# A change to a kernel

A Trainium2 kernel in raw Bass. Each change is traced through the code before it is run; then its result is given, and at the end why.

## The inputs

The reference program's inputs, by name, type and shape:

~~~text
L0_attn_x: float32 [1, 2048, 128]
L0_attn_Wq: float32 [16, 128]
L0_attn_bq: float32 [16]
L0_attn_Wk: float32 [16, 128]
L0_attn_bk: float32 [16]
L0_attn_Wv: float32 [128, 128]
L0_attn_bv: float32 [128]
L0_attn_gamma: float32 [1]
L0_ffn_gate_w: float32 [128, 64]
L0_ffn_gate_bias: float32 [64]
L0_ffn_all_gate_proj: float32 [64, 128, 96]
L0_ffn_all_up_proj: float32 [64, 128, 96]
L0_ffn_all_down_proj: float32 [64, 96, 128]
L0_ffn_sh_gate: float32 [128, 192]
L0_ffn_sh_up: float32 [128, 192]
L0_ffn_sh_down: float32 [192, 128]
L1_attn_W_off: float32 [128, 64]
L1_attn_b_off: float32 [64]
L1_attn_W_attn: float32 [128, 32]
L1_attn_b_attn: float32 [32]
L1_attn_W_out: float32 [128, 128]
L1_attn_b_out: float32 [128]
L1_ffn_gate_w: float32 [8, 128]
L1_ffn_gate_up_proj: float32 [8, 1024, 128]
L1_ffn_down_proj: float32 [8, 128, 512]
~~~

## The kernel

This version passes the check below. Parts that the changes do not touch are left out, as marked.

~~~python
import math
from contextlib import ExitStack
import concourse.bass as bass
import numpy as np
from concourse import mybir
P = 128
T = 2048
NT = T // P
BANK = 512
CH = 512
NC = T // CH
H = 8
DQK, DV = 2, 16
G = 2
HG = H // G
KROWS = 9 * DQK
KSC = KROWS + 3
EPS = 1e-5
E0, TOP0, SCALE0 = 64, 6, 2.5
E1, TOP1 = 8, 2
HP, PT = 32, 4
H0, SH = 96, 192
TILES0 = (T * TOP0 + E0 * (P - 1)) // P
PAIRS0 = (TILES0 + 1) // 2
BLOCKS0 = E0 * T // P
NXP = 6
NYP = 4
I1 = 512
ROUND = 1.5 * 2.0 ** 23
XW = P + 1 + E1
# ... lines 31 to 36 stand in the diff
PF_COLS = [("vx", P), ("vy", P), ("rows", 2 * P)]
PB_COLS = [("ud", 2 * P), ("selq", 2 * P), ("selk", 4 * P)]
def columns(cols):
    at, out = 0, {}
    for name, n in cols:
        out[name] = (at, at + n)
        at += n
    return out, at
FC, NF = columns(F32_COLS)
BC, NB = columns(BF_COLS)
PFC, NPF = columns(PF_COLS)
PBC, NPB = columns(PB_COLS)
DIRS = 32
PARTS = 3 * 2 * H * DQK
HIGH_PARTS, MIDDLE_PARTS = (1, 2, 4, 6), (3, 5, 7, 8)
def constants():
    c = {}
    p = np.arange(P)
    c["ident"] = c["identb"] = np.eye(P)
# ... lines 56 to 89 left out
    selw, sela, selb = np.zeros((P, 2, P)), np.zeros((P, 2, P)), np.zeros((P, 4, P))
    for m in range(2):
        selw[64 + 16 * m + p // 8, m, p] = 1
# ... lines 93 to 95 left out
    c["selw"], c["sela"], c["selb"] = selw.reshape(P, -1), sela.reshape(P, -1), selb.reshape(P, -1)
# ... lines 97 to 108 left out
def build(nc, a, out):
# ... lines 110 to 118 left out
    with ctx:
        def sb(name, shape, dt=f32, stack=ctx):
            return stack.enter_context(nc.sbuf_tensor(name, shape, dt))
        sems = {}
        def sem(name):
            if name not in sems:
                sems[name] = ctx.enter_context(nc.semaphore(name))
            return sems[name]
        CF = sb("CF", [P, NF])
        CB = sb("CB", [P, NB], bf16)
        X = sb("X", [P, NT, P])
# ... lines 130 to 157 left out
        slot0 = sb("slot0", [P, NT, TOP0], i32)
        slotc = sb("slotc", [P, NT, TOP0], i32)
        og = sb("og", [P, 16])
        wtok = sb("wtok", [P, NT, TOP0])
        PS = ctx.enter_context(nc.psum_tensor("PS", [P, 8 * BANK], f32))
        def cf(name, lo=0, hi=None):
            s, e = FC[name]
            return CF[:, s + lo:(s + hi if hi else e)]
# ... lines 166 to 174 left out
        def bank(b, n=1):
            return PS[:, b * BANK:(b + n) * BANK]
# ... lines 177 to 225 left out
        GB = sb("GB", [P, NT, TOP0, P], f32, home)
        home.close()
        low = ExitStack()
        sb("unused1", [P, 27488], f32, low)
        W1D = sb("W1D", [P, E1, I1 // P, P], f32, low)
        W1GU = sb("W1GU", [P, E1, 2 * I1], f32, low)
        low.close()
        lk = ExitStack()
        sb("unused2", [P, E0 * 2 * H0], f32, lk)
        OL = sb("OL", [P, 4, 2 * HP], f32, lk)
        TS = sb("TS", [P, NT, 3 * HP], f32, lk)
        ix = [sb(f"ix{i}", [P, 4, HP], f32, lk) for i in range(4)]
        lmax = sb("lmax", [P, 4, 8], f32, lk)
        TI = sb("TI", [2 * HP, T], bf16, lk)
        TW = sb("TW", [3 * HP, T], f32, lk)
        OH = [sb(f"OH{i}", [P, CH], f32, lk) for i in range(4)]
        WE = [sb(f"WE{i}", [P, CH], f32, lk) for i in range(2)]
        AW = [sb(f"AW{i}", [P, CH], f32, lk) for i in range(2)]
        PR = [sb(f"PR{i}", [P, CH], f32, lk) for i in range(2)]
# ... lines 245 to 251 stand in the diff
        key1 = sb("key1", [P, 4, E1], f32, lk)
        mask1 = sb("mask1", [P, 4, E1], f32, lk)
        MB = sb("MB", [P, NT, E1], bf16, lk)
        top1 = sb("top1", [P, 4, 8], f32, lk)
        rmax1 = sb("rmax1", [P, 4], f32, lk)
        root_off = sb("root_off", [P, 4], f32, lk)
        passed = sb("passed", [P, E1, NT], f32, lk)
        prod = sb("prod", [P, E1, E1], f32, lk)
        ntile = sb("ntile", [P, E1], f32, lk)
        upto = sb("upto", [P, E1], f32, lk)
        over = sb("over", [P, TILES1, 1 + E1], f32, lk)
        onehot = sb("onehot", [P, TILES1, E1], f32, lk)
        below1 = sb("below1", [1, TILES1, E1], f32, lk)
        tilef = sb("tilef", [1, 3, TILES1], f32, lk)
        tiles1 = sb("tiles1", [1, 2, TILES1], i32, lk)
        slot = sb("slot", [P, NT, TOP1], i32, lk)
        lk.close()
# ... lines 269 to 284 left out
        IN_FLIGHT = 3
# ... lines 286 to 301 left out
            c, g, half = ROUNDS[rnd]
            return rnd, c, g, half, n, hp
        def place_of(u):
            return u - ROUND_START[UNITS[u][0]]
        ACT_RELUS = (14, 25, 27, 31)
        LATE_RELUS = (18, 21, 25)
        def routing_place(u):
            rnd, c, g, half, n, hp = pair_of(u)
            if c >= 1 and half is None and g == 0:
                return place_of(u)
            return u - ROUND_START[HALVES] if half == 0 else -1
        def late_place(u):
            return u - ROUND_START[HALVES + 2] if pair_of(u)[3] == 1 else -1
        def sums_at(rnd):
            c, g, half = ROUNDS[rnd]
            return (6 + rnd % 2) * BANK if half is None else 6 * BANK + g * HALF
        def relu_on_act(u):
# ... lines 319 to 324 stand in the diff
            at = (2 * row + side) * P + i
            return nc.values_load_multi_w_load_instructions(
                table[0:1, at:at + n], engines=(engine,), min_val=0, max_val=top,
                skip_runtime_bounds_check_because="DVE bounds every number of the table to the blocks and experts there are")[1]
        @block.sync
        def _(sp):
            def load(dst, src, name="loaded"):
                sp.dma_start(dst, src).then_inc(sem(name), 16)
            def rows_in(q):
                load(X[:, 4 * q:4 * q + 4, :], a["x"][q * CH:(q + 1) * CH, :].rearrange("(t p) c -> p t c", p=P), f"rows_in{q}")
            rows_in(0)
            rows_in(2)
            load(CF[:, 0:P], a["consts"][:, 0:P], "qkv_loaded")
            load(wqk[:, :], a["wqk"], "qkv_loaded")
            load(bqk[:, :], a["bqk"], "qkv_loaded")
            load(wvt[:, :], a["wvt"], "qkv_loaded")
            load(bvb[:, :], a["bv"].partition_broadcast(P), "qkv_loaded")
# ... lines 342 to 396 left out
            sp.wait_ge(sem("scattered0"), 16 * NT * TOP0)
# ... lines 398 to 430 left out
        def _(pe):
            mm = nc.tensor.matmul
            ident = cf("ident")
            def turned(q):
                pe.wait_ge(sem("xn_ready"), q + 1)
                for t in range(4 * q, 4 * q + 4):
                    last = nc.tensor.transpose(PS[:, t * P:(t + 1) * P], XN[:, t, 0:P], ident)
# ... lines 438 to 446 left out
            def extents(c):
# ... lines 448 to 452 left out
                for g in range(G):
                    last = mm(bank(2 * (c % 2) + g), cp("ud", g)[0:PARTS, :], SPL[0:PARTS, c * CH:(c + 1) * CH], start=True, stop=True)
                last.then_inc(sem("extent_psum"), 1)
            def spread(n):
# ... lines 457 to 464 left out
                mm(bank(4 + n % 4), lhs, rhs, start=True, stop=True).then_inc(sem("spread"), 1)
# ... lines 466 to 506 left out
            for c in range(NC):
                mm(bank(4 + c), cb("identb"), QS[1][:, c * CH:(c + 1) * CH], start=True, stop=False, skip_group_check=True)
            pe.wait_ge(sem("bound_ready"), 4)
            for c in range(2, NC):
                mm(bank(c), cb("identb"), QS[0][:, c * CH:(c + 1) * CH], start=True, stop=False, skip_group_check=True)
            pe.wait_ge(sem("single_ready"), MR_READY)
            for g in range(G):
                for t in range(NT):
                    last = mm(PS[:, 4 * g * BANK + t * P:4 * g * BANK + (t + 1) * P], MR[:, g, t, :], cb("identb"),
                              start=(g == 0 and t < NT // 2), stop=True, skip_group_check=True)
                last.then_inc(sem("mrows_psum"), 1)
            def heads_of(u):
                rnd, c, g, half, n, hp = pair_of(u)
                for h in ((hp,) if half is None else range(2)):
                    for k in range(2):
                        r = slice(64 * k, 64 * k + 64)
                        o = bank(2 * (u % 3) + k)
# ... lines 524 to 528 left out
            def scores(u):
# ... lines 530 to 532 left out
                for o, keys, r, x, first in heads_of(u):
                    last = mm(o, keys, QS[g][r, x], start=first, stop=True, skip_group_check=not first)
                last.then_inc(sem("scores_done"), 1)
            def shifted(u):
# ... lines 537 to 541 left out
                for o, keys, r, x, first in heads_of(u):
                    last = mm(o, keys, QM[g][r, x], start=False, stop=True, skip_group_check=True)
                last.then_inc(sem("logits_done"), 1)
            def values(u):
# ... lines 546 to 553 left out
                for j in range(HG):
                    last = mm(PS[32 * j:32 * j + 32, at:at + HALF], VS[:, n, g * HG + j, :],
                              PB[u // 2 % 3][:, 2 * (j % 2) + j // 2, q], start=(n == 0 and hp == 0), stop=(n == NT - 1),
                              skip_group_check=True)
                last.then_inc(sem("values_done"), 1)
            def sums_turned(p, b):
# ... lines 560 to 565 left out
                for tt in range(2):
                    for g in range(G):
                        x = slice((2 * (p % 2) + tt) * P, (2 * (p % 2) + tt + 1) * P)
                        last = nc.tensor.transpose(PS[:, b * BANK + (2 * tt + g) * P:b * BANK + (2 * tt + g + 1) * P],
                                                   OT[g][:, x], ident)
                last.then_inc(sem("o_psum"), 1)
            def rows_turned(s, b):
# ... lines 573 to 575 left out
                for i in range(n):
                    last = nc.tensor.transpose(PS[:, b * BANK + i * P:b * BANK + (i + 1) * P], XN[:, t0 + i, 0:P], ident)
# ... lines 578 to 585 left out
            def counts0(s, b):
# ... lines 587 to 590 left out
                mm(o, cb("before"), chosen[:, t0:t0 + n, :].rearrange("p t e -> p (t e)"), start=True, stop=False,
                   skip_group_check=True)
                for i in range(n - 1):
                    mm(o[:, (i + 1) * E0:].rearrange("p (t e) -> p t e", e=E0), cb("onesb"),
                       chosen[:, t0 + i, :].unsqueeze(1).to_broadcast([P, n - 1 - i, E0]), start=False, stop=False,
                       skip_group_check=True)
                last = mm(o.rearrange("p (t e) -> p t e", e=E0), cb("onesb"), earlier[:, :].unsqueeze(1).to_broadcast([P, n, E0]),
                          start=False, stop=True, skip_group_check=True)
# ... lines 599 to 641 left out
            for t in range(2):
                mm(totals, cb("onesb"), chosen[:, NT - 2 + t, :], start=(t == 0), stop=False, skip_group_check=True)
            mm(totals, cb("onesb"), earlier[:, :], start=False, stop=True, skip_group_check=True).then_inc(sem("single_psum"), 1)
            pe.wait_ge(sem("single_ready"), TABLE_COLS)
            for k in range(2):
                for h in range(2):
                    last = mm(PS[0:1, 2 * BANK + (2 * k + h) * P:2 * BANK + (2 * k + h + 1) * P], tcol[:, k, h:h + 1], ident,
                              start=True, stop=True)
            last.then_inc(sem("table_psum"), 1)
            def pair_turned(i):
# ... lines 652 to 654 left out
                for k in range(2):
                    last = nc.tensor.transpose(PS[:, (i % 2) * BANK + k * P:(i % 2) * BANK + (k + 1) * P], XP[i % NXP][:, k, :], ident)
# ... lines 657 to 689 left out
                    pair_turned(i + 3)
                pair_down(i)
            def shared(q):
                x = slice(q * CH, (q + 1) * CH)
                for i in range(2):
                    u = 2 * q + i
                    if u >= 2:
                        pe.wait_ge(sem("shared_hidden"), u - 1)
                    for k, b, name in ((0, i, "shared_gate"), (1, 2 + i, "shared_up")):
                        mm(bank(b)[0:H0, :], wshg[:, k * SH + i * H0:k * SH + (i + 1) * H0], XT[:, x], start=True,
                           stop=True).then_inc(sem(name), 1)
            def shared_down(q):
                pe.wait_ge(sem("shared_hidden"), 2 * q + 2)
                if q >= 2:
                    pe.wait_ge(sem("shared_added"), q - 1)
                for t in range(4):
                    o = bank(4 + q % 2)[:, t * P:(t + 1) * P]
# ... lines 707 to 715 stand in the diff
            def chunk_turned(n, name, q, b):
                pe.wait_ge(sem(name), q + 1)
                if n >= 2:
                    pe.wait_ge(sem("rows_out"), n - 1)
                for i in range(4):
                    last = nc.tensor.transpose(PS[:, b * BANK + i * P:b * BANK + (i + 1) * P], XN[:, 4 * q + i, 0:P], ident)
                last.then_inc(sem("rows_turned"), 1)
            def offsets(q):
                pe.wait_ge(sem("rows_out"), TURN_OF_LOOKUP[q] + 1)
                if q >= 1:
                    pe.wait_ge(sem("ol_taken"), q)
                    pe.wait_ge(sem("filled_act"), 2 * q)
                for i in range(4):
                    last = mm(PS[:, BANK + i * 64:BANK + (i + 1) * 64], XT[:, (4 * q + i) * P:(4 * q + i + 1) * P], wol[:, :],
                              start=True, stop=True)
                last.then_inc(sem("ol_psum"), 1)
            def router1(q):
# ... lines 733 to 738 left out
            def counts1(q):
# ... lines 740 to 742 left out
                for t in range(4 * q):
                    mm(o, cb("onesb"), MB[:, t, :].unsqueeze(1).to_broadcast([P, 4, E1]), start=(t == 0), stop=False,
                       skip_group_check=True)
                pe.wait_ge(sem("chosen1"), q + 1)
                mm(o, cb("before"), MB[:, 4 * q:4 * q + 4, :], start=(q == 0), stop=False, skip_group_check=True)
                for i in range(3):
                    last = mm(o[:, i + 1:4, :], cb("onesb"), MB[:, 4 * q + i, :].unsqueeze(1).to_broadcast([P, 3 - i, E1]),
                              start=False, stop=(i == 2), skip_group_check=True)
                last.then_inc(sem("counts1_psum"), 1)
                if q == NC - 1:
                    for t in range(NT):
                        last = mm(totals1, cb("onesb"), MB[:, t, :], start=(t == 0), stop=(t == NT - 1), skip_group_check=True)
                    last.then_inc(sem("single_psum"), 1)
            def tables():
                pe.wait_ge(sem("single_ready"), DX_READY)
                mm(PS[:, 7 * BANK:7 * BANK + P], cf("ones"), wout[:, :], start=True, stop=True)
                mm(PS[:, 7 * BANK + P:7 * BANK + P + 8], cf("selx"), dx[:, :], start=True, stop=True).then_inc(sem("single_psum"), 1)
            def weights_turned(q):
                pe.wait_ge(sem("ts_ready"), q + 1)
                if q >= 1:
                    pe.wait_ge(sem("rows_out"), TURN_OF_ROUTER[q - 1] + 1)
                for i in range(4):
                    last = nc.tensor.transpose(PS[0:96, 2 * BANK + i * P:2 * BANK + (i + 1) * P], TS[:, 4 * q + i, :], ident)
                last.then_inc(sem("ts_psum"), 1)
            FILLS = [("b", 0), ("b", 1), ("b", 2), ("w", 0), ("b", 3), ("w", 1), ("a", 0), ("r", 0), ("a", 1), ("r", 1)]
            def fills(q):
                x = slice(q * CH, (q + 1) * CH)
                pe.wait_ge(sem("ti_ready"), 2 * q + 1)
                for kind, i in FILLS:
                    if q == NC - 1 and (kind, i) == ("r", 0):
# ... lines 773 to 781 stand in the diff
                        if i == 3:
                            pe.wait_ge(sem("filled_dve"), 9 * q + 1)
                        last = mm(bank(3 + i % 3), cb("selb")[0:32, i * P:(i + 1) * P], TI[0:32, x], start=True, stop=True)
                    elif kind == "a":
                        pe.wait_ge(sem("filled_dve"), 9 * q + 2 + i)
                        last = mm(bank(4 + i), cb("sela")[32:64, i * P:(i + 1) * P], TI[32:64, x], start=True, stop=True)
# ... lines 788 to 793 stand in the diff
                    last.then_inc(sem("fill_psum"), 1)
            def lookup(q):
                if q >= 1:
                    pe.wait_ge(sem("counts1_out"), q)
                pe.wait_ge(sem("filled_dve"), 9 * q + 9)
                for i in range(4):
                    o = PS[:, 7 * BANK + i:7 * BANK + i + 1]
                    last = mm(o, PR[0][:, i * P:(i + 1) * P], cf("ones", 0, 1), start=True, stop=True, skip_group_check=True)
                last.then_inc(sem("lookup_psum"), 1)
            for q in range(NC - 1):
                if q >= 1:
                    chunk_turned(TURN_OF_ROUTER[q - 1], "xn3_ready", q - 1, 2)
                chunk_turned(TURN_OF_LOOKUP[q], "xn2_ready", q, 0)
# ... lines 807 to 819 stand in the diff
            router1(NC - 2)
            pe.wait_ge(sem("filled_act"), 2 * NC - 2)
            spare_products(8)
            weights_turned(NC - 1)
            fills(NC - 1)
            lookup(NC - 1)
            pe.wait_ge(sem("filled_act"), 2 * NC)
            spare_products(10)
            chunk_turned(TURN_OF_ROUTER[NC - 1], "xn3_ready", NC - 1, 2)
            router1(NC - 1)
            counts1(NC - 1)
            def slots_turned(j):
                pe.wait_ge(sem(f"xg_loaded{j % NXG}"), 16 * (j // NXG + 1))
                if j >= 2:
                    pe.wait_ge(sem("turned_out"), j - 1)
                nc.tensor.transpose(PS[:, (j % 2) * BANK:(j % 2) * BANK + P], XG[j % NXG][:, 0:P], ident).then_inc(sem("turned"), 1)
            def gate_up(j):
                pe.wait_ge(sem("turned_out"), j + 1)
# ... lines 838 to 870 left out
        def _(act):
            A = nc.scalar.activation
# ... lines 873 to 877 left out
            def norm_out(q):
                act.wait_ge(sem("xt_psum"), q + 1)
                nc.scalar.copy(XT[:, q * CH:(q + 1) * CH], bank(q)).then_inc(sem("xt_ready"), 1)
            def high_part(c):
                x = slice(c * CH, (c + 1) * CH)
                act.wait_ge(sem("f_ready"), c + 1)
                nc.scalar.copy(TB[0][:, x], F[:, x]).then_inc(sem("part_ready"), 1)
            def middle_part(c):
                x = slice(c * CH, (c + 1) * CH)
                act.wait_ge(sem("rest1_ready"), c + 1)
                nc.scalar.copy(TB[1][:, x], F[:, x]).then_inc(sem("part_ready"), 1)
            def norm0_act(q):
                act.wait_ge(sem("xn_ready"), q)
                act.wait_ge(sem("norm_terms"), SHIFT_AT[q])
                for t in range(4 * q, 4 * q + 4):
                    last = A(XN[:, t, 0:P], X[:, t, :], ACT.Identity, bias=shift[:, t:t + 1], scale=rstd[:, t:t + 1])
                last.then_inc(sem("xn_ready"), 1)
            def values_out(c):
# ... lines 896 to 898 left out
                nc.scalar.copy(VS[:, 4 * c:4 * c + 4, :, 0:DV], bank(c).rearrange("p (t h d) -> p t h d", h=H, d=DV)).then_inc(
# ... lines 900 to 918 left out
            for n in range(24):
# ... lines 920 to 924 left out
                nc.scalar.copy(o[:, c * CH:(c + 1) * CH], bank(4 + n % 4)).then_inc(sem("copied"), 1)
            act.wait_ge(sem("mrows_psum"), 1)
            nc.scalar.copy(QM[0][:, T // 2:], bank(2, 2)).then_inc(sem("copied"), 1)
            act.wait_ge(sem("mrows_psum"), 2)
            nc.scalar.copy(QM[1][:, 0:T // 2], bank(4, 2)).then_inc(sem("copied"), 1)
            nc.scalar.copy(QM[1][:, T // 2:], bank(6, 2)).then_inc(sem("copied"), 1)
            def sums_out(rnd):
# ... lines 932 to 936 left out
                nc.scalar.copy(OT[g][:, x], PS[:, sums_at(rnd):sums_at(rnd) + x.stop - x.start]).then_inc(sem("sums_taken"), 1)
            def rows_out(s, b):
                t0, n = SUBS[s]
                act.wait_ge(sem("xt_psum"), NC + s + 1)
                nc.scalar.copy(XT[:, t0 * P:(t0 + n) * P], bank(b)[:, 0:n * P]).then_inc(sem("xt_ready"), 1)
            def gates0_out(s, b):
                act.wait_ge(sem("gates0_psum"), s + 1)
                A(sc[:, tiles_of(s), :], PS[:, b * BANK:b * BANK + SUBS[s][1] * E0].rearrange("p (t e) -> p t e", e=E0), ACT.Exp,
                  scale=-1.0).then_inc(sem("gates0_out"), 1)
            for u in range(N_PAIRS):
                rnd, c, g, half, n, hp = pair_of(u)
                r = place_of(u)
                if u + 1 < N_PAIRS and relu_on_act(u + 1):
                    act.wait_ge(sem("scores_done"), u + 2)
                    A(pair_banks(u + 1), pair_banks(u + 1), ACT.Relu, scale=4.0).then_inc(sem("act_relu_done"), 1)
# ... lines 952 to 954 left out
                if half is None:
                    A(PB[u // 2 % 3][:, 2 * hp:2 * hp + 2, :], pair_banks(u).rearrange("p (j q) -> p j q", j=2),
                      ACT.Exp).then_inc(sem("exp_done"), 1)
                else:
                    A(PB[u // 2 % 3][:, :, (u % 2) * HALF:(u % 2 + 1) * HALF].rearrange("p (h k) q -> p k h q", h=2),
# ... lines 960 to 973 left out
            def pair_out(i):
# ... lines 975 to 977 left out
                nc.scalar.copy(YP[i % NYP][:, :, :], PS[:, (6 + i % 2) * BANK:(6 + i % 2) * BANK + 2 * P].rearrange(
# ... lines 979 to 983 left out
                    blocks = numbers(mybir.EngineType.Activation, 1, 1, i, 4, BLOCKS0)
                if i >= NXP:
                    act.wait_ge(sem("pair_turned"), i - NXP + 1)
                act.dma_start(XP[i % NXP][:, 1, :], slots0_dram[ds(blocks[i % 4], 1)].squeeze(0)).then_inc(
                    sem(f"xp_loaded{i % NXP}"), 16)
            act.wait_ge(sem("table_ready"), 1)
            act.wait_ge(sem("scattered0"), 16 * NT * TOP0)
            for i in range(NXP):
                odd_in(i)
            for i in range(PAIRS0):
                act.wait_ge(sem("pair_gates"), i + 1)
                if i >= 2:
                    act.wait_ge(sem("pair_hidden"), i - 1)
                A(SP2[i % 2][:, 0:2 * P], PS[0:H0, (2 + i % 2) * BANK:(2 + i % 2) * BANK + 2 * P], ACT.Silu).then_inc(
                    sem("pair_silu"), 1)
                if i + NXP < PAIRS0:
                    odd_in(i + NXP)
# ... lines 1001 to 1007 stand in the diff
                A(SHS[u % 2], bank(u % 2)[0:H0, :], ACT.Silu).then_inc(sem("shared_silu"), 1)
            def chunk_out(n, q, b):
                act.wait_ge(sem("rows_turned"), n + 1)
                nc.scalar.copy(XT[:, q * CH:(q + 1) * CH], bank(b)).then_inc(sem("rows_out"), 1)
            table_turn = iter(range(1, 12))
            def table_ahead(function):
                A(epsc[:, next(table_turn):][:, :1], epsc[:, 0:1], function)
            def deviation(name, q):
                t = slice(4 * q, 4 * q + 4)
                act.wait_ge(sem(name), q + 1)
                A(rstd[:, t], moments[:, t, 1], ACT.Sqrt, bias=epsc[:, 0:1]).then_inc(sem("deviations"), 1)
            def router1_exp(q):
                t = slice(4 * q, 4 * q + 4)
                act.wait_ge(sem("router1_ready"), q + 1)
                A(pr1[:, t, :], pr1[:, t, :], ACT.Exp).then_inc(sem("scores1_ready"), 1)
            def lookup_exp(q):
                t = slice(4 * q, 4 * q + 4)
                act.wait_ge(sem("logits_ready"), q + 1)
                A(TS[:, t, 64:96], TS[:, t, 64:96], ACT.Exp).then_inc(sem("exps_ready"), 1)
            def lookup_out(q):
                x = slice(q * CH, (q + 1) * CH)
                act.wait_ge(sem("ts_psum"), q + 1)
                nc.scalar.copy(TI[:, x], PS[0:64, 2 * BANK:3 * BANK]).then_inc(sem("ti_ready"), 1)
                nc.scalar.copy(TW[64:96, x], PS[64:96, 2 * BANK:3 * BANK]).then_inc(sem("ti_ready"), 1)
                for m in range(2):
# ... lines 1033 to 1039 stand in the diff
                    deviation("moments3", q - 1)
                deviation("moments2", q)
                table_ahead(ACT.Exp)
                if q >= 1:
                    chunk_out(TURN_OF_ROUTER[q - 1], q - 1, 2)
                chunk_out(TURN_OF_LOOKUP[q], q, 0)
# ... lines 1046 to 1052 stand in the diff
            table_ahead(ACT.Exp)
            chunk_out(TURN_OF_LOOKUP[NC - 1], NC - 1, 0)
            chunk_out(TURN_OF_ROUTER[NC - 2], NC - 2, 2)
            lookup_exp(NC - 1)
            router1_exp(NC - 2)
            lookup_out(NC - 1)
            table_ahead(ACT.Sqrt)
            deviation("moments3", NC - 1)
            table_ahead(ACT.Exp)
            chunk_out(TURN_OF_ROUTER[NC - 1], NC - 1, 2)
            router1_exp(NC - 1)
            def weights_placed(j):
                expert = act.value_load(tiles1[0:1, 0, j:j + 1], min_val=0, max_val=E1 - 1)
                if j >= 2:
                    act.wait_ge(sem("up_done"), j - 1)
                nc.scalar.copy(WB[j % 2][:, :], W1GU[:, ds(expert, 1), :].squeeze(1)).then_inc(sem("w_placed"), 1)
            act.wait_ge(sem("w1_loaded"), 32 * E1)
            act.wait_ge(sem("experts_known"), 1)
            weights_placed(0)
            weights_placed(1)
            for j in range(TILES1):
# ... lines 1074 to 1076 left out
                A(SG[j % 2][:, :], bank(2 + 2 * (j % 2)), ACT.Silu).then_inc(sem("gate_silu"), 1)
# ... lines 1078 to 1080 left out
        def _(pool):
# ... lines 1082 to 1145 left out
            def chunk_scatter(s, first, last, pace):
# ... lines 1147 to 1149 left out
                for n in range(first, last):
                    t, k = SUBS[s][0] + n // TOP0, n % TOP0
# ... lines 1152 to 1162 left out
            for s in range(NC - 1):
# ... lines 1164 to 1168 left out
                if s < NC - 2:
                    chunk_scatter(s, 0, 4 * TOP0, 4)
# ... lines 1171 to 1181 left out
            chunk_scatter(3, 8, 2 * TOP0, None)
            chunk_scatter(4, 0, 2 * TOP0, None)
# ... lines 1184 to 1200 left out
            def gathers(q, first, last):
                for n in range(first, last):
                    t, k = 4 * q + n // TOP0, n % TOP0
                    g = TOP0 * t + k
                    if g >= IN_FLIGHT:
                        pool.wait_ge(sem(f"gathered{g % IN_FLIGHT}"), 16 * (g // IN_FLIGHT))
                    gp.indirect_dma_start(GB[:, t, k, :], None, y0_dram.rearrange("b p d -> (b p) d"),
                                          bass.IndirectOffsetOnAxis(ap=slotc[:, t, k:k + 1], axis=0)).then_inc(
                                              sem(f"gathered{g % IN_FLIGHT}"), 16)
# ... lines 1210 to 1217 left out
            gathers(0, 0, 4 * TOP0)
            for q in range(1, NC):
                gathers(q, 0, TOP0)
                gathers(q, TOP0, 4 * TOP0)
# ... lines 1222 to 1236 left out
        def _(dve):
            v = nc.vector
            TS_, TT, STT = v.tensor_scalar, v.tensor_tensor, v.scalar_tensor_tensor
# ... lines 1240 to 1245 left out
            def step(ins):
                dve.wait_ge(sem("dve_step"), marked(ins))
# ... lines 1248 to 1272 left out
            v.tensor_copy(padrow[:, P:P + 1].bitcast(i32), cf("tok", NT, NT + 1)).then_inc(sem("pad_ready"), 1)
# ... lines 1274 to 1278 left out
            def rest(c):
                x = slice(c * CH, (c + 1) * CH)
                dve.wait_ge(sem("part_ready"), HIGH_PARTS[c])
                STT(F[:, x], TB[0][:, x], cf("psel")[0:PARTS, 0:1], F[:, x], ALU.mult, ALU.add).then_inc(sem("rest1_ready"), 1)
            def split(c):
                x = slice(c * CH, (c + 1) * CH)
                dve.wait_ge(sem("part_ready"), MIDDLE_PARTS[c])
                STT(SPL[0:PARTS, x], TB[1][:, x], cf("psel")[0:PARTS, 1:2], F[:, x], ALU.mult, ALU.add).then_inc(
# ... lines 1287 to 1299 left out
            for c in range(NC):
                dve.wait_ge(sem("extent_psum"), c + 1)
                v.reduce_max(ext[:, :, c], bank(2 * (c % 2), 2).rearrange("p (g k) -> p g k", g=G), AX.X).then_inc(
# ... lines 1303 to 1307 left out
            v.tensor_copy(XN[:, :, P:P + 1].bitcast(i32), cf("tok", 0, NT).unsqueeze(2)).then_inc(sem("rows_ready"), 1)
            dve.wait_ge(sem("single_psum"), CORNERS_PSUM)
            step(v.tensor_copy(vtb[:, :], PS[:, 0:G * P]))
            step(STT(vtx[:, :], vtb[:, :], cf("ksel")[:, 0:1], PS[:, 0:G * P], ALU.mult, ALU.add))
            step(v.tensor_copy(vtb[:, :], vtx[:, :]))
            STT(VV[:, :], vtb[:, :], cf("ksel")[:, 1:2], vtx[:, :], ALU.mult, ALU.add).then_inc(sem("single_ready"), 1)
            bound, above, rest = (small[:, i, :] for i in range(3))
            for i in range(4):
                dve.wait_ge(sem("bound_psum"), i + 1)
                v.reduce_max(bound[:, i * 32:(i + 1) * 32],
                             bank(2 * (i % 2), 2).rearrange("p (a b) -> p a b", b=DIRS), AX.X).then_inc(sem("bound_ready"), 1)
            dve.wait_ge(sem("bound_ready"), 4)
            step(STT(above, bound, 5.0, bound, ALU.mult, ALU.max))
# ... lines 1321 to 1328 left out
            TT(QM[0][:, 0:T // 2], bank(0, 2), QS[0][:, 0:T // 2], ALU.add).then_inc(sem("single_ready"), 1)
            def sums_scaled(p, b):
# ... lines 1331 to 1333 left out
                o = bank(b).rearrange("p (a b) -> p a b", b=32)
                step(v.reciprocal(og[:, :], o[:, :, DV]))
                STT(TQ[:, (p % 2) * 2 * P:(p % 2 + 1) * 2 * P].rearrange("p (a b) -> p a b", b=DV), o[:, :, 0:DV], gam[:, 0:1],
# ... lines 1337 to 1350 left out
            def chunk_choose(s):
# ... lines 1352 to 1356 left out
                step(v.memset(top8[:, 0:n, TOP0:8], -3e38))
# ... lines 1358 to 1361 left out
            def chunk_slots(s, b):
# ... lines 1363 to 1365 left out
                TT(keyed[:, t, :], PS[:, b * BANK:b * BANK + n * E0].rearrange("p (t e) -> p t e", e=E0),
                   cf("base0").unsqueeze(1).to_broadcast([P, n, E0]), ALU.add).then_inc(sem("counts0_out"), 1)
# ... lines 1368 to 1372 left out
                TS_(slot0[:, t, :], tops[:, t, 0:TOP0], -1.0, None, ALU.add).then_inc(sem("slots0_ready"), 1)
# ... lines 1374 to 1425 left out
            def tiles_counted():
# ... lines 1427 to 1429 left out
                step(TT(passed0[:, :, :], PS[:, 0:E0].unsqueeze(2).to_broadcast([P, E0, NT]),
                        cf("k16").unsqueeze(1).to_broadcast([P, E0, NT]), ALU.is_gt))
# ... lines 1432 to 1435 left out
            def table_columns():
                jno = cf("jno")
# ... lines 1438 to 1444 left out
                step(STT(tcol[:, 1, :], tcol[:, 2, :], float(T // P), tcol[:, 4, :], ALU.mult, ALU.add))
                TS_(tcol[:, 1, :], tcol[:, 1, :], float(BLOCKS0), None, ALU.min).then_inc(sem("single_ready"), 1)
            def rows_found():
                step(STT(delta[:, :], scan[0][:, E0 - 1:2 * E0 - 1], float(P), cf("base0"), ALU.mult, ALU.subtract))
                step(STT(keyed[:, :, :], keyed[:, :, :], 1.0, delta[:, :].unsqueeze(1).to_broadcast([P, NT, E0]), ALU.add, ALU.add))
# ... lines 1450 to 1453 left out
                TS_(slotc[:, :, :], tops[:, :, 0:TOP0], -1.0, None, ALU.add).then_inc(sem("slotc_ready"), 1)
# ... lines 1455 to 1464 left out
            match = chosen[:, :, :].rearrange("p t e -> p (t e)").bitcast(f32)[:, 0:TOP0 * E0].rearrange("p (k e) -> p k e", e=E0)
            MATCHES = 3 * NT + 5
            match_mark = 0
            def weights_matched(n):
# ... lines 1469 to 1472 left out
                if n < 3 * NT:
                    if part == 0:
                        ins = TT(match, keyed[:, t, :].unsqueeze(1).to_broadcast([P, TOP0, E0]),
                                 tops[:, t, 0:TOP0].unsqueeze(2).to_broadcast([P, TOP0, E0]), ALU.is_equal)
                    elif part == 1:
                        ins = TT(match, match, sc[:, t, :].unsqueeze(1).to_broadcast([P, TOP0, E0]), ALU.mult)
                    else:
                        ins = v.reduce_sum(wtok[:, t, :], match, AX.X)
                elif n == 3 * NT:
                    ins = v.reduce_sum(rsum0[:, :], wtok[:, :, :], AX.X)
# ... lines 1483 to 1488 left out
                else:
                    ins = TT(wtok[:, :, :], wtok[:, :, :], rsum0[:, :].unsqueeze(2).to_broadcast([P, NT, TOP0]), ALU.mult)
# ... lines 1491 to 1500 left out
                if i + 3 < PAIRS0:
                    pair_turned_out(i + 3)
                if 2 <= i < 2 + MATCHES:
                    weights_matched(i - 2)
            dve.wait_ge(sem("dve_step"), match_mark)
            dve.wait_ge(sem("pair_down"), PAIRS0)
            def shared_hidden(q):
                for i in range(2):
                    u = 2 * q + i
                    dve.wait_ge(sem("shared_silu"), u + 1)
                    dve.wait_ge(sem("shared_up"), u + 1)
                    if u >= 2:
                        dve.wait_ge(sem("shared_down"), u // 2)
                    TT(SHH[i], bank(2 + i)[0:H0, :], SHS[i], ALU.mult).then_inc(sem("shared_hidden"), 1)
            def shared_added(q):
                dve.wait_ge(sem("shared_down"), q + 1)
                TT(X[:, 4 * q:4 * q + 4, :], X[:, 4 * q:4 * q + 4, :], bank(4 + q % 2).rearrange("p (t c) -> p t c", c=P),
# ... lines 1518 to 1527 stand in the diff
                    last = v.bn_aggr(moments[:, t, :], stats[:, t, :])
                last.then_inc(sem(name), 1)
            def scaled(n, q, name):
                t = slice(4 * q, 4 * q + 4)
                dve.wait_ge(sem("deviations"), n + 1)
                step(v.reciprocal(rstd[:, t], rstd[:, t]))
                step(STT(root_off[:, :], rstd[:, t], -0.5, rstd[:, t], ALU.mult, ALU.mult))
                step(STT(root_off[:, :], moments[:, t, 1], EPS, root_off[:, :], ALU.add, ALU.mult))
                step(STT(rstd[:, t], root_off[:, :], 1.5, rstd[:, t], ALU.add, ALU.mult))
                for t in range(4 * q, 4 * q + 4):
                    last = TS_(XN[:, t, 0:P], X[:, t, :], moments[:, t, 0:1], rstd[:, t:t + 1], ALU.subtract, ALU.mult)
                last.then_inc(sem(name), 1)
            def lookup_index(q):
                t = slice(4 * q, 4 * q + 4)
                if q == 0:
                    dve.wait_ge(sem("rows_out"), 1)
                    TS_(dx[:, :], cf("amask"), XT[:, 0:1], None, ALU.mult).then_inc(sem("single_ready"), 1)
# ... lines 1545 to 1553 left out
                step(STT(mag, off, -1.0, off, ALU.mult, ALU.max))
# ... lines 1555 to 1557 left out
                step(STT(adj, idx, ROUND, mag, ALU.subtract, ALU.is_gt))
                step(STT(mag, idx, ROUND, adj, ALU.subtract, ALU.subtract))
# ... lines 1560 to 1570 left out
                STT(TS[:, t, 0:32], TS[:, t, 32:64], -16.0, idx, ALU.mult, ALU.add).then_inc(sem("ts_ready"), 1)
            def lookup_tables():
                dve.wait_ge(sem("single_psum"), TABLES_PSUM)
                v.tensor_copy(cw[:, :], PS[:, 7 * BANK:7 * BANK + P])
                TT(BD[:, :].rearrange("p (h q) -> p h q", q=8), PS[:, 7 * BANK + P:7 * BANK + P + 8].unsqueeze(1).to_broadcast([P, 8, 8]),
                   cf("bdmask").rearrange("p (h q) -> p h q", q=8), ALU.mult).then_inc(sem("single_ready"), 1)
            def filled(q, between=None):
                t = slice(4 * q, 4 * q + 4)
                for d in range(4):
                    dve.wait_ge(sem("fill_psum"), 8 * q + d + 1)
                    TS_(OH[d][:, :], bank(3 + d % 3), cf("bval"), None, ALU.is_equal).then_inc(sem("filled_dve"), 1)
                for i in range(2):
                    dve.wait_ge(sem("fill_psum"), 8 * q + 5 + 2 * i)
                    dve.wait_ge(sem("filled_act"), 2 * q + i + 1)
                    STT(AW[i][:, :], bank(4 + i), cf("aval"), WE[i][:, :], ALU.is_equal, ALU.mult).then_inc(sem("filled_dve"), 1)
                    if i == 0 and between is not None:
                        between()
                TT(X[:, t, :], X[:, t, :], boutb[:, :].unsqueeze(1).to_broadcast([P, 4, P]), ALU.add).then_inc(sem("x_biased"), 1)
                for i in range(2):
                    dve.wait_ge(sem("fill_psum"), 8 * q + 6 + 2 * i)
                    dve.wait_ge(sem("filled_dve"), 9 * q + 5 + i)
                    TT(PR[i][:, :], bank(2 * i), AW[i][:, :], ALU.mult).then_inc(sem("filled_dve"), 1)
                dve.wait_ge(sem("filled_dve"), 9 * q + 8)
                TT(PR[0][:, :], PR[0][:, :], PR[1][:, :], ALU.add).then_inc(sem("filled_dve"), 1)
            def looked_up(q):
                t = slice(4 * q, 4 * q + 4)
                dve.wait_ge(sem("lookup_psum"), q + 1)
                dve.wait_ge(sem("x_biased"), q + 1)
                for i in range(4):
                    last = STT(X[:, 4 * q + i, :], cw[:, :], PS[:, 7 * BANK + i:7 * BANK + i + 1], X[:, 4 * q + i, :], ALU.mult, ALU.add)
                last.then_inc(sem("x_lookup"), 1)
                dve.wait_ge(sem("x_lookup"), q + 1)
                for i in range(4 * q, 4 * q + 4):
                    last = v.bn_stats(stats[:, i, :], X[:, i, :])
                step(last)
# ... lines 1606 to 1628 left out
            def router1_slots(q):
                t = slice(4 * q, 4 * q + 4)
                dve.wait_ge(sem("counts1_psum"), q + 1)
                TT(key1[:, :, :], PS[:, 7 * BANK + 64:7 * BANK + 64 + 4 * E1].rearrange("p (t e) -> p t e", e=E1),
                   cf("base0", 0, E1).unsqueeze(1).to_broadcast([P, 4, E1]), ALU.add).then_inc(sem("counts1_out"), 1)
# ... lines 1634 to 1643 left out
            for i in range(4):
                combined(0, i)
                if i < 2:
                    shared_hidden(2 + i)
                    shared_added(2 + i)
            moments_of(0, "moments2")
            step(v.memset(over[:, :, 0:1], 1.0))
            for q in range(NC - 1):
                if q >= 1:
                    scaled(TURN_OF_ROUTER[q - 1], q - 1, "xn3_ready")
                scaled(TURN_OF_LOOKUP[q], q, "xn2_ready")
                if q >= 1:
                    router1_logits(q - 1)
                combined(q + 1, 0)
                if q >= 1:
                    router1_chosen(q - 1)
                lookup_index(q)
                if q >= 1:
                    router1_slots(q - 1)
# ... lines 1663 to 1681 stand in the diff
            router1_logits(NC - 2)
            router1_chosen(NC - 2)
            filled(NC - 1, lambda: router1_slots(NC - 2))
            looked_up(NC - 1)
            moments_of(NC - 1, "moments3")
            scaled(TURN_OF_ROUTER[NC - 1], NC - 1, "xn3_ready")
            router1_logits(NC - 1)
            router1_chosen(NC - 1)
            router1_slots(NC - 1)
            dve.wait_ge(sem("single_psum"), TOTALS1)
            step(TT(passed[:, :, :], PS[:, 5 * BANK:5 * BANK + E1].unsqueeze(2).to_broadcast([P, E1, NT]),
                    cf("k16").unsqueeze(1).to_broadcast([P, E1, NT]), ALU.is_gt))
            step(v.reduce_sum(ntile[:, :], passed[:, :, :], AX.X))
            step(TT(prod[:, :, :], ntile[:, :].unsqueeze(1).to_broadcast([P, E1, E1]),
                    cf("tri").rearrange("p (a b) -> p a b", b=E1), ALU.mult))
            step(v.reduce_sum(upto[:, :], prod[:, :, :], AX.X))
            tileno = cf("tileno")
# ... lines 1699 to 1704 left out
            step(STT(tilef[:, 2, :], tilef[:, 0, :], float(NT), tilef[:, 1, :], ALU.mult, ALU.add))
# ... lines 1706 to 1722 left out
            for j in range(TILES1):
# ... lines 1724 to 1729 left out
                TT(HT[j % 2][:, :], bank(3 + 2 * (j % 2)), SG[j % 2][:, :], ALU.mult).then_inc(sem("hidden_done"), 1)
# ... lines 1731 to 1744 left out
def _layout(i):
# ... lines 1746 to 1749 left out
    for part in range(3):
        for n, w, b, scale in ((0, "L0_attn_Wk", "L0_attn_bk", 1.0), (1, "L0_attn_Wq", "L0_attn_bq", 0.2 / math.sqrt(DQK))):
            r = slice((2 * part + n) * H * DQK, (2 * part + n + 1) * H * DQK)
            wqk[:, r], bqk[r, 0], bqk[r, 1] = f[w].T, f[b], scale
# ... lines 1754 to 1780 left out
~~~

## The check

Each version is built for the chip and then run in the instruction-level simulator with its race detector on. The run must end, and the outputs must be finite and agree with the reference within bounds. A version can fail by a data race, a semaphore race, a deadlock, NaN or inf, wrong values, a read of memory that it has not written, or a refusal by the build. The simulator fills memory that was never written with NaN and refuses most reads of bytes that still belong to an earlier tile.

## Change 1, to the kernel above

~~~diff
--- before.py
+++ after.py
@@ -31,6 +31,7 @@
 TILES1 = (T * TOP1 + E1 * (P - 1)) // P
 BLOCKS1 = E1 * T // P
 NXG = 7
+NDG = 5
 F32_COLS = [("ident", P), ("ksel", 2), ("psel", 2), ("bval", 1), ("aval", 1), ("selx", P), ("amask", 8),
             ("bdmask", 64), ("ones", P), ("selw", 2 * P), ("k16", NT), ("tri", E1 * E1), ("tileno", TILES1), ("tok", NT + 1), ("base0", E0), ("jno", 2)]
 BF_COLS = [("identb", P), ("selb", 4 * P), ("sela", 2 * P), ("before", P), ("onesb", P)]
@@ -245,7 +246,7 @@
         SHS, SHH = ([OH[2 * k + i][0:H0, :] for i in range(2)] for k in range(2))
         dx = sb("dx", [P, 8], f32, lk)
         BD = sb("BD", [P, P // 2], f32, lk)
-        routed = sb("routed", [P, P], f32, lk)
+        DG = sb("DG", [P, NDG, TOP0, P], f32, lk)
         cw = sb("cw", [P, P], f32, lk)
         pr1 = sb("pr1", [P, NT, E1], f32, lk)
         pm1 = sb("pm1", [P, 4, E1], f32, lk)
@@ -319,6 +320,8 @@
             return routing_place(u) in ACT_RELUS or late_place(u) in LATE_RELUS
         def relus(u, on_act):
             return sum(relu_on_act(w) == on_act for w in range(u + 1))
+        def routed_sums():
+            return PS[:, 6 * BANK:6 * BANK + P]
         def pair_banks(u):
             return bank(2 * (u % 3), 2)
         def numbers(engine, row, side, i, n, top):
@@ -707,9 +710,22 @@
                     for i in range(2):
                         last = mm(o, SHH[i][:, t * P:(t + 1) * P], wshd[:, i, :], start=(i == 0), stop=(i == 1))
                 last.then_inc(sem("shared_down"), 1)
+            def routed(t):
+                pe.wait_ge(sem("weights_spread"), t + 1)
+                if t >= 1:
+                    pe.wait_ge(sem("routed_added"), t)
+                for k in range(TOP0):
+                    g = TOP0 * t + k
+                    pe.wait_ge(sem(f"gathered{g % IN_FLIGHT}"), 16 * (g // IN_FLIGHT + 1))
+                    last = mm(routed_sums(), DG[:, t % NDG, k, :], GB[:, t, k, :], start=(k == 0), stop=(k == TOP0 - 1),
+                              skip_group_check=True)
+                last.then_inc(sem("routed_psum"), 1)
             for q in range(NC):
                 shared(q)
                 shared_down(q)
+                if q >= 1:
+                    routed(q - 1)
+            routed(NC - 1)
             def spare_products(n):
                 for _ in range(n):
                     mm(bank(6), cb("onesb"), cb("selb"), start=True, stop=True)
@@ -773,9 +789,7 @@
                         counts1(q - 1)
                     if kind == "w":
                         pe.wait_ge(sem("ti_ready"), 2 * q + 2)
-                        if i == 0 and q >= 1:
-                            pe.wait_ge(sem("filled_act"), 2 * q - 1)
-                        mm(bank(6 if i == 0 else 1), cf("selw")[64:96, i * P:(i + 1) * P], TW[64:96, x], start=True,
+                        mm(bank(2 if i == 0 else 1), cf("selw")[64:96, i * P:(i + 1) * P], TW[64:96, x], start=True,
                            stop=True).then_inc(sem("weights_psum"), 1)
                         continue
                     if kind == "b":
@@ -788,6 +802,8 @@
                     else:
                         pe.wait_ge(sem("single_ready"), TABLES_READY)
                         pe.wait_ge(sem("filled_dve"), 9 * q + 2 + 2 * i)
+                        if i == 1:
+                            pe.wait_ge(sem("filled_act"), 2 * q + 1)
                         o = bank(2 * i)
                         mm(o[0:64, :], BD[:, :], OH[2 * i][:, :], start=True, stop=True, skip_group_check=True)
                         last = mm(o[64:P, :], BD[:, :], OH[2 * i + 1][:, :], start=True, stop=True, skip_group_check=True)
@@ -807,13 +823,17 @@
                 if q >= 1:
                     router1(q - 1)
                 offsets(q)
+                routed(4 * q + 4)
                 if q == 0:
                     tables()
                 else:
                     counts1(q - 1)
                 weights_turned(q)
+                routed(4 * q + 5)
                 fills(q)
+                routed(4 * q + 6)
                 lookup(q)
+                routed(4 * q + 7)
             chunk_turned(TURN_OF_LOOKUP[NC - 1], "xn2_ready", NC - 1, 0)
             chunk_turned(TURN_OF_ROUTER[NC - 2], "xn3_ready", NC - 2, 2)
             offsets(NC - 1)
@@ -1001,7 +1021,18 @@
                 if i >= 1:
                     pair_out(i - 1)
             pair_out(PAIRS0 - 1)
+            def weights_spread(t):
+                if t >= NDG:
+                    act.wait_ge(sem("routed_psum"), t - NDG + 1)
+                for k in range(TOP0):
+                    last = A(DG[:, t % NDG, k, :], cf("ident"), ACT.Identity, scale=wtok[:, t, k:k + 1])
+                last.then_inc(sem("weights_spread"), 1)
             for u in range(2 * NC):
+                if u == 2:
+                    act.wait_ge(sem("gathered0"), 16)
+                    weights_spread(0)
+                if u >= 4:
+                    weights_spread(u - 3)
                 act.wait_ge(sem("shared_gate"), u + 1)
                 if u >= 2:
                     act.wait_ge(sem("shared_hidden"), u - 1)
@@ -1033,7 +1064,7 @@
                     act.wait_ge(sem("weights_psum"), 2 * q + m + 1)
                     if q >= 1:
                         act.wait_ge(sem("filled_dve"), 9 * (q - 1) + 5 + m)
-                    nc.scalar.copy(WE[m][:, :], bank(6 if m == 0 else 1)).then_inc(sem("filled_act"), 1)
+                    nc.scalar.copy(WE[m][:, :], bank(2 if m == 0 else 1)).then_inc(sem("filled_act"), 1)
             table_ahead(ACT.Sqrt)
             for q in range(NC - 1):
                 if q >= 1:
@@ -1046,7 +1077,10 @@
                 if q >= 1:
                     router1_exp(q - 1)
                 lookup_exp(q)
+                weights_spread(4 * q + 5)
                 lookup_out(q)
+                for t in range(4 * q + 6, min(4 * q + 9, NT)):
+                    weights_spread(t)
                 table_ahead(ACT.Sqrt)
             deviation("moments2", NC - 1)
             deviation("moments3", NC - 2)
@@ -1518,10 +1552,9 @@
                    ALU.add).then_inc(sem("shared_added"), 1)
             def combined(q, i):
                 t = 4 * q + i
-                for k in range(TOP0):
-                    g = TOP0 * t + k
-                    dve.wait_ge(sem(f"gathered{g % IN_FLIGHT}"), 16 * (g // IN_FLIGHT + 1))
-                    step(STT(X[:, t, :], GB[:, t, k, :], wtok[:, t, k:k + 1], X[:, t, :], ALU.mult, ALU.add))
+                dve.wait_ge(sem("routed_psum"), t + 1)
+                TT(X[:, t, :], X[:, t, :], routed_sums(), ALU.add).then_inc(sem("routed_added"), 1)
+                dve.wait_ge(sem("routed_added"), t + 1)
                 step(v.bn_stats(stats[:, t, :], X[:, t, :]))
             def moments_of(q, name):
                 for t in range(4 * q, 4 * q + 4):
@@ -1663,19 +1696,12 @@
                 combined(q + 1, 1)
                 if q == 0:
                     lookup_tables()
-                if q < NC - 2:
-                    filled(q)
-                    combined(q + 1, 2)
-                    looked_up(q)
-                    moments_of(q, "moments3")
-                    combined(q + 1, 3)
-                    moments_of(q + 1, "moments2")
-                else:
-                    filled(q, lambda: combined(NC - 1, 2))
-                    combined(q + 1, 3)
-                    moments_of(q + 1, "moments2")
-                    looked_up(q)
-                    moments_of(q, "moments3")
+                filled(q)
+                combined(q + 1, 2)
+                looked_up(q)
+                moments_of(q, "moments3")
+                combined(q + 1, 3)
+                moments_of(q + 1, "moments2")
             scaled(TURN_OF_LOOKUP[NC - 1], NC - 1, "xn2_ready")
             scaled(TURN_OF_ROUTER[NC - 2], NC - 2, "xn3_ready")
             lookup_index(NC - 1)
~~~

### Trace

1. The hunks in order:
 - `NDG = 5` is new.
 - `routed` [P,P] becomes `DG` [P,5,6,128] f32 in stack `lk`.
 - `routed_sums()` names the first 128 columns of PSUM bank 6.
 - PE `routed(t)` waits on `weights_spread`, `routed_added` and `gathered*`, and increments `routed_psum`; it is called after `shared_down`.
 - The "w" fill for i == 0 moves from bank 6 to bank 2 and drops a wait.
 - The "r" fill for i == 1 gains a wait on `filled_act`.
 - `routed` is placed four times in each round of the lookup loop `for q in range(NC - 1)`.
 - ACT `weights_spread(t)` writes `DG`, in the shared loop and in the lookup loop.
 - The `WE[0]` copy reads bank 2.
 - `combined` adds bank 6 to X.
 - The DVE order for q = 2 becomes the common one.

2. New product operands. `DG[:, t % NDG, k, :]` holds ident scaled by `wtok`, f32 [128,128]. `GB[:, t, k, :]` is f32 [128,128] and the output is 512 B of one bank. diag(w).T @ GB gives w*GB, summed over k = 0..5 with start at k = 0. The PE group is closed by `stop` at k = 5, and bank 6 holds no other open group. Legal, and the arithmetic matches the removed STT chain.

3. Is the DG ring safe? `weights_spread(5)` reuses slot 0 and waits `routed_psum` >= 1. t = 8 waits for 4, t = 15 waits for 11. Each wait frees exactly the slot's last reader (t-5). The DVE side: `routed(t)` waits `routed_added` >= t before it rewrites bank 6, and `combined` waits `routed_psum` >= t+1. Closed by `pe.wait_ge(sem("routed_added"), t)`.

4. Do the counts deadlock?
 - Shared phase: ACT spreads t = 0 at u = 2, and 1..4 at u = 4..7. None has t >= 5, so none waits on PE. PE runs `routed(0)` after q = 1, and `routed(3)` last.
 - q = 0: PE `routed(4)` needs spread 5 (done) and added 4 (`combined(0,3)`). ACT `weights_spread(5)` needs psum 1. PE `routed(5)` needs added 5, from `combined(1,0)`, which DVE runs before `lookup_index(0)`.
 - `routed(6)` follows `fills(0)`. It needs added 6 from `combined(1,1)`, before `filled(0)`. `combined(1,2)` follows `filled(0)`, whose fills are already issued. `lookup(0)` needs `filled_dve` 9, which precedes `combined(1,2)`. `routed(7)` needs added 7.
 - q = 2: ACT spreads 13, then 14 and 15; PE runs 12..15 and DVE `combined(3,0..3)`. No cycle.

5. Bank 2 in `fills`. `weights_turned` writes bank 2, ACT reads it and raises `ti_ready` to 2q+2, and the "w" product waits for that. ACT copies it into `WE[0]` and raises `filled_act` to 2q+1. The "r" 1 product writes bank 2 after the new wait of 2q+1. The dropped wait protected bank 6 only. Closes.

6. Bank 6 against `spare_products(8)` and the earlier `pair_out`. ACT runs `pair_out(PAIRS0 - 1)` before `weights_spread(0)`, which `routed(0)` awaits. `chunk_turned(TURN_OF_LOOKUP[NC - 1], "xn2_ready", ...)` waits for `scaled`, after `combined(3,3)` has read bank 6, and it comes before those spare products. `spare_products(10)` comes later in PE's order; other calls of `spare_products`, if any, are left out.

7. Space. DG is 5*6*128*4 = 15360 B where `routed` took 512 B: 14848 B more. Everything of `lk` up to `lk.close()` is printed, so offsets from its base can be added up:
 - unused2 64*192*4 = 49152; OL 1024 -> 50176; TS 6144 -> 56320; ix 2048 -> 58368; lmax 128 -> 58496.
 - TI 4096 -> 62592; TW 8192 -> 70784; OH 8192 -> 78976; WE, AW, PR 12288 -> 91264; dx 32, BD 256 -> 91552.
 - DG 15360 -> 106912; cw 512 -> 107424; pr1 512 -> 107936; pm1, key1, mask1 384 -> 108320; MB 256 -> 108576; top1 128 -> 108704; rmax1 and root_off 32 -> 108736.
 - passed 512 -> 109248; prod 256 -> 109504; ntile and upto 64 -> 109568.
 - TILES1 = 5112 // 128 = 39. over 39*9*4 = 1404 -> 110972; onehot 1248 -> 112220; below1 1248 -> 113468; tilef 468 -> 113936; tiles1 312 -> 114248; slot 128 -> 114376.

8. What else holds those bytes? `low` opens at the same point, after `home.close()`, and `low.close()` returns to it before `lk` opens. `low` skips `unused1` = 27488*4 = 109952 B, then places W1D (16384 B) at 109952..126336 and W1GU after it. Before the change `lk` ended at 114376 - 14848 = 99528, below 109952. Now it passes it by 4424 B. Padding could only raise this.
 The bytes of `over` from 109952 on, and all of `onehot`, `below1`, `tilef`, `tiles1` and `slot`, share addresses with W1D experts 0..2.

9. Does GB clash as well? GB is 49152 B, exactly W1D + W1GU; its base stands in lines left out. If it lay at W1D's offset, the overlap would be GB t = 0 and 1. The first tail write, `v.memset(over[:, :, 0:1], 1.0)`, follows `combined(0, 3)`, hence `routed_psum` 4, by which time PE has read them. That overlap would close. DG itself ends at 106912, below the region.

10. Are W1D and the tail live together? ACT waits `w1_loaded` 32*E1 and `experts_known`, then `value_load(tiles1[0:1, 0, j:j + 1])` for j up to 38, while the expert loop needs the W1D weights. `tiles1` at 113936 is 3984 B into W1D, inside expert 1 on partition 0. `over` and `onehot` cover expert 0 on all partitions. Both contents cannot survive.

11. Is there an order between the weight DMAs and the DVE writes? The loads' lines are left out. Printed DVE lines from `router1_slots(NC - 1)` through the `passed`, `ntile` and `tilef` steps contain no wait on `w1_loaded`. Nothing in those lines orders the DVE's late writes of `over`, `onehot` or `tilef` after the load, and a load meant to be ahead of the expert loop would run beside them. The Trainium skill's DMA page gives only the completion semaphore as order between a DMA and a reader or writer. A load held until after the tables would instead destroy `tiles1` and `slot`, and an earlier completed one would have its weights overwritten.

12. Weighing. Waits, ring and banks close. The fault is DG pushing the end of `lk` into W1D. It is wrong on every schedule; the form most likely met first is the race detector seeing W1D's DMA against DVE accesses to `over`, `onehot` or `tiles1`. Finite wrong values come second, should hidden waits order them. The forecast is a data race.

Verdict before the run: it fails with a data race (chance of passing: 8 in 100).

### Result

The version read memory that it had not written, or went out of bounds.

~~~text
RuntimeError: Attempt to read data for sbuf tensor W1D (id: 108) accessed memory that's potentially conflicting with
  - over (line 122, 
~~~

## Trying a fix

Step 8 found it: `over` ends at about 111,000, beyond 109952 where W1D starts, hence the message naming both; its text is cut there. The end of `lk`, 114376 without padding, must drop by at least 4424 B. One DG slot is 3072 B, so two must go: `NDG = 3`.

~~~diff
--- before.py
+++ after.py
@@ -32,5 +32,5 @@
 BLOCKS1 = E1 * T // P
 NXG = 7
-NDG = 5
+NDG = 3
 F32_COLS = [("ident", P), ("ksel", 2), ("psel", 2), ("bval", 1), ("aval", 1), ("selx", P), ("amask", 8),
             ("bdmask", 64), ("ones", P), ("selw", 2 * P), ("k16", NT), ("tri", E1 * E1), ("tileno", TILES1), ("tok", NT + 1), ("base0", E0), ("jno", 2)]
~~~

DG shrinks by 6144 B, so `lk` ends at 108232 without padding, about 1,700 B below W1D. The new risk is earlier ring waits: `weights_spread(t)` now needs `routed_psum` t - 2. `weights_spread(4)` needs `routed(1)`, issued after `shared_down(2)`, whose inputs end with u = 5. In the lookup rounds, 4q+5 needs `routed(4*q + 2)` and 4q+8 needs `routed(4*q + 5)`, both issued without later spreads. No cycle appears; a fault hidden in left-out lines remains possible. Chance of passing: 88 in 100.

The patched version passed the check.

The run confirms that the version passes with `NDG = 3`; it was not run on a chip. The patch cures the overlap and keeps the change, but gives up two `DG` slots, so spreads wait for a product three tiles back. "Two must go" holds only for a repair by the ring alone: a larger `unused1` would also part the tensors, if space above allows, and was not tried. No other printed place needs mending.

## Why change 1 failed

The rule that decides the case comes from the check: the simulator refuses most reads of bytes that still belong to another tile, and it needs no missing wait for that. Before the change nothing but distance protected these lines: `lk` ended about 10,400 B below the first expert's weights. The reading instruction is likely an expert product.

A chip would be expected to compute wrong results (not run): by the code's layout, the expert weights and the live tile tables occupy the same bytes, and whichever is written later destroys the other's data.

The trace in hindsight. Steps 7, 8 and 10 reached the cause, and their sums, padding apart, recount correctly. The choice of failure went wrong in steps 11 and 12. Step 11 argued that "Nothing in those lines orders the DVE's late writes" after the load, and step 12 turned that into the race detector as the form "most likely met first". That no wait stands in the printed DVE lines does not show that the accesses are unordered, since an order can pass through other semaphores.

Step 12 kept only wrong values as the alternative. It never weighed the check's own sentence, that the simulator "refuses most reads of bytes that still belong to an earlier tile". Two differently named tensors on the same bytes with both in use are that case, and it is met even when every access is ordered.

Step 12 also said that the overlap is wrong on every schedule, which is a statement about contents and does not select the race detector.

To carry over. When a tensor grows in a stack that shares its base with another hand-placed stack, add up the end of the grown stack against the other's first live tensor. If two tensors used together overlap, weigh the simulator's ownership refusal before a race, since it needs no missing wait.
